# A change to a kernel

A Trainium2 kernel in raw Bass. Each change is traced through the code before it is run; then its result is given, and at the end why.

## The inputs

From the reference program:

~~~python
kernel_name = 'mk_flamingo_gated_d2_seqx_r4_7173f2'
~~~

The reference program's inputs, by name, type and shape:

~~~text
x: float32 [16, 128, 256]
ctx_1024: float32 [16, 128, 256]
mask_Bx1xS2_bk0: bool [16, 1, 128]
g_xattn: float32 [2]
g_ffn: float32 [2]
L0_ffn_Wg: float32 [256, 8]
L0_ffn_W_in: float32 [8, 256, 1024]
L0_ffn_W_out: float32 [8, 512, 256]
L1_xattn_Wq: float32 [256, 256]
L1_xattn_bq: float32 [256]
L1_xattn_Wk: float32 [256, 256]
L1_xattn_bk: float32 [256]
L1_xattn_Wv: float32 [256, 256]
L1_xattn_bv: float32 [256]
L1_ffn_gate_w: float32 [8, 256]
L1_ffn_w1: float32 [8, 256, 1024]
L1_ffn_w2: float32 [8, 1024, 256]
~~~

## The kernel

This version passes the check below. Parts that the changes do not touch are left out, as marked.

~~~python
import math
from contextlib import ExitStack
import numpy as np
import concourse.bass as bass
from concourse import mybir
ALU = mybir.AluOpType
ACT = mybir.ActivationFunctionType
AX = mybir.AxisListType
F32 = mybir.dt.float32
F32R = mybir.dt.float32r
BF16 = mybir.dt.bfloat16
F16 = mybir.dt.float16
# ... lines 13 to 15 left out
P = 128
NB, S, D = 16, 128, 256
T = NB * S
DC = D // P
E, K = 8, 2
QB = 4
NQ = NB // QB
# ... lines 23 to 26 left out
CAP = math.ceil(K * T / E * 1.25)
CT = CAP // P
# ... lines 29 to 33 left out
NA = max(TILES0, 2 * PAIRS1)
# ... lines 35 to 39 left out
PIECES = 4
# ... lines 41 to 58 left out
MAP_BLOCKS = 2
# ... lines 60 to 79 left out
def build(nc, x, ctxt, mask, g_xattn, g_ffn, wg0, w_in, w_out, wq, bq, wk, bk, wvT, wv, bvc, bv, wg1T, w1, w2, cf_d, out):
    with ExitStack() as ctx:
        def sb(name, shape, dt=F32):
            return ctx.enter_context(nc.sbuf_tensor(name, shape, dt))
        def sem(name):
            return ctx.enter_context(nc.semaphore(name))
# ... lines 86 to 94 left out
        vv = sb("vv", [P, NB, D])
        xn = sb("xn", [P, 2, QB, D])
        xT = sb("xT", [P, DC, QN])
        h1 = flat(cT_all[:, :, :])[:, 0:GROUPS * 512]
# ... lines 99 to 103 left out
        hhi, hlo = (sb(n, [P, FB0 * CAP], F32R) for n in ("hhi", "hlo"))
        mask_at = flat(cx[:, 0:QB, :]).bitcast(BF16)
        qT = flat(cx[:, 2 * QB:3 * QB, :]).rearrange("p (c n) -> p c n", c=DC)
# ... lines 107 to 113 stand in the diff
        bqbk = sb("bqbk", [P, DC])
        q_bias = sb("q_bias", [P, DC])
# ... lines 116 to 122 stand in the diff
        tg = sb("tg", [P, 4])
        tg2 = sb("tg2", [P, 1])
        sums = sb("sums", [P, 2, QB])
# ... lines 126 to 163 left out
        def context_at(q):
            return cT_all[:, :, q * QN:(q + 1) * QN]
# ... lines 166 to 173 left out
        PA, PB, PC, PD = psum("PA"), psum("PB"), psum("PC"), psum("PD")
# ... lines 175 to 177 left out
        wvg_psum = PA[:, 0, 0:(DC + 1) * E]
        def c(name):
            return cf[:, CF[name][0]:CF[name][1]]
        ident, decay = c("ident"), c("decay")
        before, ones_b = (cb[:, a:b] for a, b in (CB["before"], CB["ones"]))
# ... lines 183 to 198 left out
        def yk(q, k):
            return ((ys[:, 0:QB, :], ys[:, QB:2 * QB, :]),
                    (xg[:, 2 * CT - QB:2 * CT, :], ring[:, 0:QB * D].rearrange("p (b d) -> p b d", b=QB)))[q % 2][k]
        cf_in, cb_ready, g_in, small_in, mask_in = (sem(n) for n in (
            "cf_in", "cb_ready", "g_in", "small_in", "mask_in"))
        x_in = [sem(f"x_in{q}") for q in range(NQ)]
        ctx_in = [sem(f"ctx_in{q}") for q in range(NQ)]
# ... lines 206 to 212 stand in the diff
        var_ready, sd_ready = sem("var_ready"), sem("sd_ready")
        mean_ready, square_ready = sem("mean_ready"), sem("square_ready")
        ln_ready, root2_ready = sem("ln_ready"), sem("root2_ready")
# ... lines 216 to 227 left out
        win_in, wout_in = [[sem(f"{n}{layer}") for layer in (0, 1)] for n in ("win_in", "wout_in")]
        win_hi, win_lo, wout_hi, wout_lo = [[sem(f"{n}{layer}") for layer in (0, 1)] for n in (
            "win_hi", "win_lo", "wout_hi", "wout_lo")]
        g0_in = [sem(f"g0_in{s}") for s in range(2 * CT)]
        s0_out = [sem(f"s0_out{s}") for s in range(2 * CT)]
        xt0_done, xt0_hi, xt0_lo, hid0_done, gelu_done, hid0_used, h0_hi, h0_lo = (sem(n) for n in (
            "xt0_done", "xt0_hi", "xt0_lo", "hid0_done", "gelu_done", "hid0_used", "h0_hi", "h0_lo"))
        y0_done, y0_evac, ys0_free = sem("y0_done"), sem("y0_evac"), sem("ys0_free")
# ... lines 236 to 252 left out
        EV1 = {at: k + 1 for k, at in enumerate((
            ("cT", 0), ("v", 0), ("xT", 0), ("s", 0), ("w", 0), ("xT", 1), ("xT", 2), ("xT", 3), ("wv", 0),
            ("cT", 1), ("v", 1), ("cT", 2), ("cT", 3), ("v", 2), ("v", 3)))}
# ... lines 256 to 262 stand in the diff
            return context_at(NQ - 1) if q % 2 else xT[:, :, :]
# ... lines 264 to 270 stand in the diff
                if 0 <= q < NQ:
                    EV2[n, q] = len(EV2) + 1
        VAR, COEF, XN = {}, {}, {}
# ... lines 274 to 292 left out
        def piece_in(w, n):
# ... lines 294 to 300 left out
        def y1_at(par, t):
            return (PC, PD)[par][:, t, :]
# ... lines 303 to 308 left out
        def _(sp):
            for q in range(NQ):
                sp.dma_start(xs[:, q * QB:(q + 1) * QB, :],
                             x[q * QB:(q + 1) * QB].rearrange("b p d -> p b d")).then_inc(x_in[q], 16)
                if q == 0:
                    sp.dma_start(cf[:, :], cf_d).then_inc(cf_in, 16)
                sp.dma_start(cx[:, q * QB:(q + 1) * QB, :],
                             ctxt[q * QB:(q + 1) * QB].rearrange("b p d -> p b d")).then_inc(ctx_in[q], 16)
                if q == 0:
# ... lines 318 to 324 stand in the diff
                    for n, w in enumerate((wg0, wg1T)):
                        sp.dma_start(wg[:, n, :, 0:E], w.rearrange("(c p) e -> p c e", p=P)).then_inc(small_in, 16)
            sp.dma_start(wv_rows, wv.rearrange("(c p) d -> p c d", p=P)).then_inc(wv_in, 16)
            sp.dma_start(mask8[:, :], mask.rearrange("b o s -> (b o s)").partition_broadcast(P)).then_inc(mask_in, 16)
            def load(layer, wanted, first):
                src, n = ((w_in_v, w_out_v), (w1_v, w2_v))[layer][1 - first], (DC, (FB0, FB1)[layer])[1 - first]
                dst = raw[:, 0:WIN] if first else raw[:, WIN:WIN + (WOUT0, WOUT1)[layer]]
                sp.dma_start(dst.rearrange("p (c f) -> p c f", c=n), src[wanted])\
                    .then_inc((win_in if first else wout_in)[layer], 16)
            load(0, 0, False)
            sp.wait_ge(zero_ready, 1)
            for n in range(K * NQ):
                sp.dma_start(tiles(y_rows, n * QN, QB), ys[:, 0:QB, :]).then_inc(zero_out, 16)
            for q in range(NQ):
                if q == NQ - 1:
                    sp.wait_ge(ret_done, NQ)
                    load(0, 0, True)
                sp.wait_ge(xn_ready, XN[1, q])
                sp.dma_start(tiles(xn_rows[0], q * QN, QB), xn[:, q % 2]).then_inc(xn_out0[q % 2], 16)
            sp.wait_ge(xt0_done, PAIRS)
            for e in range(1, E):
                for hi, lo, first in ((win_hi[0], win_lo[0], True), (wout_hi[0], wout_lo[0], False)):
                    sp.wait_ge(hi, 2 * e)
                    sp.wait_ge(lo, 2 * e)
                    load(0, e, first)
            def fetch(q):
                for k in range(K):
                    sp.dma_start(yk(q, k), tiles(y_rows, k * T + q * QN, QB)).then_inc(y_in[q], 16)
            for hi, lo, first in ((win_hi[0], win_lo[0], True), (wout_hi[0], wout_lo[0], False)):
                sp.wait_ge(hi, 2 * E)
                sp.wait_ge(lo, 2 * E)
                load(1, 0, first)
            for s in range(2 * CT):
                sp.wait_ge(s0_out[s], 16 * E // 2)
            for q in range(NQ):
                if q >= 2:
                    sp.wait_ge(yk_used, q - 1)
                fetch(q)
            for q in range(NQ):
                sp.wait_ge(pv_used, q + 1)
                sp.dma_start(tiles(out, q * QN, QB), xs[:, q * QB:(q + 1) * QB, :]).then_inc(base_out, 16)
                if q == NQ - 1:
                    sp.wait_ge(gate_rows_ready, 1)
                    sp.dma_start(tiles(xn_rows[1], 0, NB)[:, :, D:DG], gate_rows[:, :, :]).then_inc(gate_out, 16)
                sp.wait_ge(xn_ready, XN[3, q])
                sp.dma_start(tiles(xn_rows[1], q * QN, QB)[:, :, 0:D], xn[:, xn3(q)]).then_inc(xn_out1[xn3(q)], 16)
            sp.wait_ge(tab_ready, 1)
            with sp.Fori(0, PAIRS1) as j:
                changes = sp.value_load(tabi[0:1, TAB_LANDED, bass.ds(j, 1)], min_val=0, max_val=16 * (E + 1))
                with sp.If(changes > 0):
# ... lines 375 to 377 left out
                    for hi, lo, first in ((win_hi[1], win_lo[1], True), (wout_hi[1], wout_lo[1], False)):
                        sp.wait_ge(hi, need)
                        sp.wait_ge(lo, need)
                        load(1, e, first)
        @block.gpsimd
        def _(pool):
            pool.memset(ys[:, 0:QB, :], 0.0).then_inc(zero_ready, 1)
            for t in range(NQ):
# ... lines 386 to 390 left out
                if t == 0:
                    pool.wait_ge(cf_in, 16)
                    pool.wait_ge(small_in, 16 * 9)
                    pool.tensor_tensor(bqbk[:, :], bqk[:, 0, :], bqk[:, 1, :], ALU.mult).then_inc(wide_ready, 1)
                    for k in range(DC):
# ... lines 396 to 402 stand in the diff
            def gather0(e, behind=None):
                for t in range(CT):
                    s = (e % 2) * CT + t
                    if behind is not None:
                        pool.wait_ge(hid0_done, behind * STEPS0 + t + 2)
                    pool.indirect_dma_start(xg[:, s, :], None, xn_rows[0].ap(), bass.IndirectOffsetOnAxis(
                        ap=row_x[:, e % E * CT + t:e % E * CT + t + 1], axis=0)).then_inc(g0_in[s], 16)
                    if behind in (0, 1) and t < QB:
                        value_bias(behind * QB + t)
            def scatter0(e):
                for t in range(CT):
                    s = (e % 2) * CT + t
                    pool.wait_ge(y0_evac, 2 + e * CT + t + 1)
                    pool.indirect_dma_start(y_rows.ap(), bass.IndirectOffsetOnAxis(
                        ap=row_y[:, e * CT + t:e * CT + t + 1], axis=0), ys[:, s, :], None).then_inc(s0_out[s], 16)
                    if e >= 1:
                        pool.wait_ge(s0_out[s - CT if s >= CT else s + CT], 16 * ((e + 1) // 2))
                        pool.sem_inc(ys0_free, 1)
# ... lines 421 to 432 left out
            def share(q):
                pool.wait_ge(y_in[q], 32)
                n = q * QB + QB - 1
                rows = [yk(q, k)[:, QB - 1, :] for k in range(K)]
                for k in range(K):
                    ins = pool.tensor_tensor(rows[k], rows[k], gates[:, k * NB + n:k * NB + n + 1]
                                             .broadcast_to([P, D]), ALU.mult)
                for k in range(K):
                    ins.then_inc(pool_chain, 1)
                    pool.wait_ge(pool_chain, (q - 1) * K + k + 1)
# ... lines 443 to 449 stand in the diff
            early, last = slice(0, NB - QB), slice(NB - QB, NB)
            pool.wait_ge(chosen_ready, 1)
            pool.tensor_tensor(rr[:, 0, early], top[:, early, 1], top[:, early, 0], ALU.subtract)\
# ... lines 453 to 475 left out
            def gate1(p):
                for j in (2 * p, 2 * p + 1):
# ... lines 478 to 483 left out
                    pool.tensor_tensor(at, at, at_row[:, D:D + 1], ALU.add).then_inc(slot_gate_ready, 1)
# ... lines 485 to 519 left out
        def _(act):
# ... lines 521 to 533 left out
            def normalise(n, q, dst):
                act.wait_ge(coef_ready, COEF[n, q])
                for b in range(QB):
                    ins = act.activation(dst[:, b, :], xs[:, q * QB + b, :], ACT.Identity,
                                         scale=rstd[:, place(n, q), b:b + 1], bias=nmr[:, place(n, q), b:b + 1])
                ins.then_inc(xn_ready if n else xn0_ready, 1)
            def context_out(q):
                act.wait_ge(evac_ready, EV1["cT", q])
                act.activation(context_at(q), turned_at(q)[:, :, :], ACT.Copy).then_inc(evac_done, 1)
            def sums_out():
                act.wait_ge(evac_ready, EV1["s", 0])
                act.activation(flat(wg_mean[:, :, :]), wg_sum, ACT.Copy, scale=-1.0 / D).then_inc(evac_done, 1)
            def weights_out():
                act.wait_ge(evac_ready, EV1["w", 0])
                for k in range(DC):
                    act.activation(wqkT[:, k, :], PD[:, 1 - k, 0:D], ACT.Copy)
                    act.activation(q_bias[:, k:k + 1], q_bias_psum[k], ACT.Copy)
                    act.activation(wg[:, 1, k, E:E + 1], key_bias_psum[k], ACT.Copy, scale=SCALE)
                act.activation(row_term[:, :], row_term_psum, ACT.Copy, scale=SCALE).then_inc(evac_done, 1)
            def values_out(q):
                act.wait_ge(evac_ready, EV1["v", q])
                act.activation(flat(vv[:, q * QB:(q + 1) * QB, :]), flat(values_at(q)[:, :, :]), ACT.Copy)\
                    .then_inc(evac_done, 1)
            def rows_out(q):
                act.wait_ge(evac_ready, EV1["xT", q])
# ... lines 559 to 565 stand in the diff
                normalise(1, q, xn[:, q % 2])
            root(0, 0)
            normalise(0, 0, xn0[0])
            context_out(0)
# ... lines 570 to 592 left out
            def win0(e, k):
                act.wait_ge(win_in[0], e * 16 + 16)
                act.activation(whi[:, k * 2 * F0:(k + 1) * 2 * F0], raw[:, k * 2 * F0:(k + 1) * 2 * F0], ACT.Copy)\
                    .then_inc(win_hi[0], 1)
            def wout0(e, k):
                act.wait_ge(wout_in[0], e * 16 + 16)
                act.activation(whi[:, wout_half(k)], raw[:, wout_half(k)], ACT.Copy).then_inc(wout_hi[0], 1)
            def xt0(e, pair):
                act.wait_ge(xt0_done, e * PAIRS + pair + 1)
                act.activation(pair_at(xhi, pair), bank0(pair), ACT.Copy).then_inc(xt0_hi, 1)
            def hid0(e, first=False):
                for s in range(STEPS0 + 1):
# ... lines 605 to 611 left out
                    if s >= 1:
                        act.wait_ge(hid0_used, e * STEPS0 + s + 2)
                        act.activation(hid_at(hhi, s - 1), ga[:, (s - 1) % 4, :], ACT.Copy).then_inc(h0_hi, 1)
                    if s in (2, 4) and not first:
                        wout0(e, s // 2 - 1)
            def evac0(par, e, tiles_now):
                for t in tiles_now:
                    act.wait_ge(y0_done, e * CT + t + 1)
                    act.wait_ge(ys0_free, e * CT + t + 1)
                    act.activation(ys[:, par * CT + t, :], PD[:, (par * CT + t) % 2, 0:D], ACT.Copy)\
                        .then_inc(y0_evac, 1)
# ... lines 623 to 637 left out
            act.sem_inc(y0_evac, 2)
# ... lines 639 to 643 left out
            with act.Fori(0, E // 2 - 1) as i:
                for par in (1, 0):
                    e = i * 2 + 2 - par
# ... lines 647 to 661 stand in the diff
            def queries_out(q):
                act.wait_ge(evac2_ready, EV2["qT", q])
                for k in range(DC):
                    ins = act.activation(qT[:, k, :], PB[:, k, :], ACT.Identity, bias=q_bias[:, k:k + 1])
                ins.then_inc(evac2_done, 1)
            def exponents(q):
                act.wait_ge(sc_ready, q + 1)
                for b in range(QB):
                    ins = act.activation(prb[:, b, :], scores_at(q)[:, b * S:(b + 1) * S], ACT.Exp,
                                         bias=att[:, q % 2, 1, b:b + 1], scale=SCALE,
                                         accum_out=att[:, q % 2, 2, b:b + 1])
                ins.then_inc(exp_done, 1)
            def shares_turned(q):
                act.wait_ge(evac2_ready, EV2["pT", q])
                act.activation(pT[:, :, :], PA[:, 1, :].rearrange("p (b s) -> p b s", b=QB), ACT.Copy)\
                    .then_inc(evac2_done, 1)
            def last_norm(q):
# ... lines 679 to 684 stand in the diff
                rows_turned(t)
                if t >= 1:
                    exponents(t - 1)
# ... lines 688 to 702 left out
            def row_sums(q):
# ... lines 704 to 706 left out
                act.activation(mv[:, m, :, 0], sums[:, n - 1, :], ACT.Copy, scale=-1.0 / D).then_inc(mean_ready, 1)
                act.wait_ge(mean_ready, n)
                for b in range(QB):
                    ins = act.activation(junk[:, b, :], xs[:, q * QB + b, :], ACT.Square,
                                         bias=mv[:, m, b, 0:1], accum_out=mv[:, m, b, 1:2])
                ins.then_inc(square_ready, 1)
# ... lines 713 to 722 left out
            for b in range(QB):
                ins = act.activation(rr[:, 1, early + b:early + b + 1], rr[:, 0, early + b:early + b + 1], ACT.Exp,
# ... lines 725 to 805 left out
        def _(dve):
            links = [0]
            def link(ins):
                links[0] += 1
                ins.then_inc(chain, 1)
                dve.wait_ge(chain, links[0])
            def norm_stats(n, q):
                for b in range(QB):
                    ins = dve.bn_stats(stats[:, b, :], xs[:, q * QB + b, :])
                link(ins)
                for b in range(QB):
                    ins = dve.bn_aggr(mv[:, place(n, q), b, :], stats[:, b, :])
# ... lines 818 to 824 left out
            def best_two(src, tiles):
                for b in tiles:
                    ins = dve.max(top[:, b, :], src[:, b, :])
                link(ins)
                for b in tiles:
                    ins = dve.max_index(topi[:, b, :], top[:, b, :], src[:, b, :])
# ... lines 831 to 879 left out
            link(dve.tensor_copy(cb[:, :], cf[:, CF["before"][0]:CF["ones"][1]]))
# ... lines 881 to 891 left out
            def one_hots(layer):
# ... lines 893 to 896 left out
                dve.sem_inc(oh_ready, 1)
                link(dve.tensor_tensor_scan(flat(cum[:, :, :]), c("reset"), flat(oh[:, :, :]), 0.0, ALU.mult, ALU.add))
                dve.sem_inc(cum_ready, 1)
# ... lines 900 to 913 left out
            def turned_slots(layer):
# ... lines 915 to 917 left out
                dve.sem_inc(rows_ready, 1)
            slot, real = (PD[:, 0, 128 + n * NA:128 + (n + 1) * NA] for n in range(MAP_BLOCKS))
            def maps(layer, high_slot):
                dve.tensor_tensor(oha, high_slot.unsqueeze(2).broadcast_to([P, NG, NA]),
                                  c("iota_a").unsqueeze(1).broadcast_to([P, NG, NA]), ALU.is_equal)\
# ... lines 923 to 926 left out
                for n in range(MAP_PARTS):
                    at = slice(n * NG // MAP_PARTS, (n + 1) * NG // MAP_PARTS)
                    dve.tensor_tensor(ohb[:, at, :], smi[:, 1, at].unsqueeze(2).broadcast_to([P, NG // MAP_PARTS, P]),
                                      c("iota").unsqueeze(1).broadcast_to([P, NG // MAP_PARTS, P]), ALU.is_equal)\
                        .then_inc(map_ready, 1)
# ... lines 932 to 938 stand in the diff
            pick()
            link(dve.tensor_scalar(sm[:, 1, :], smi[:, 0, :], float(CAP), float(64), ALU.is_ge, ALU.mult))
            link(dve.scalar_tensor_tensor(sm[:, 2, :], eidx[:, :], float(CT), smi[:, 2, :], ALU.mult, ALU.add))
            link(dve.tensor_tensor(sm[:, 3, :], sm[:, 1, :], sm[:, 2, :], ALU.add))
            dve.wait_ge(zero_out, 16 * K * NQ)
            maps(0, sm[:, 3, :])
            link(dve.tensor_tensor(lg[:, :, :], lg[:, :, :], top[:, :, 0:1].broadcast_to([P, NB, E]), ALU.subtract))
            of_token = root_of(1)
            link(dve.tensor_tensor(lg[:, :, :], lg[:, :, :], of_token.unsqueeze(2).broadcast_to([P, NB, E]), ALU.mult))
            link(dve.tensor_tensor(rr[:, 0, :], top[:, :, 1], top[:, :, 0], ALU.subtract))
            link(dve.tensor_tensor(rr[:, 0, :], rr[:, 0, :], of_token, ALU.mult))
            dve.sem_inc(e_arg, 1)
            value_gates(0)
# ... lines 952 to 957 left out
            dve.sem_inc(target0_ready, 1)
            def gates0():
# ... lines 960 to 964 left out
                for k, p in enumerate((rr[:, 3, :], rr[:, 1, :])):
                    ins = dve.tensor_tensor(sm[:, 5, k * NB:(k + 1) * NB], p, sm[:, 4, k * NB:(k + 1) * NB], ALU.mult)
# ... lines 967 to 971 left out
                for k in range(K):
                    ins = dve.tensor_tensor(gates[:, k * NB:(k + 1) * NB], sm[:, 5, k * NB:(k + 1) * NB],
# ... lines 974 to 1017 left out
            dve.sem_inc(h0_lo, 4)
            dve.sem_inc(ys0_free, 2 * CT)
# ... lines 1020 to 1022 left out
            dve.sem_inc(hid0_used, 2)
# ... lines 1024 to 1036 left out
            def split1(before_it, hi_done, done, piece, now=range(PIECES)):
                for n in now:
                    dve.wait_ge(hi_done, before_it + n + 1)
                    low(piece(wlo, n), piece(raw, n), piece(whi, n)).then_inc(done, 1)
            def combine(q):
                dve.wait_ge(y_in[q], 32)
                for k in range(K):
                    for b in range(QB - 1 if q else QB):
                        n = q * QB + b
                        ins = dve.scalar_tensor_tensor(xs[:, n, :], yk(q, k)[:, b, :],
                                                       gates[:, k * NB + n:k * NB + n + 1], xs[:, n, :],
                                                       ALU.mult, ALU.add)
                    link(ins)
                if q:
# ... lines 1051 to 1062 stand in the diff
                quad = slice(q * QB, (q + 1) * QB)
                link(dve.tensor_tensor(lg[:, quad, :], logits[:, quad, 0:E],
                                       sd[:, place(2, q), :].unsqueeze(2).broadcast_to([P, QB, E]), ALU.mult))
                link(dve.tensor_tensor(part_lg[:, :, :], mixed[:, quad, :],
                                       att[:, q % 2, 3, :].unsqueeze(2).broadcast_to([P, QB, E]), ALU.mult))
                dve.sem_inc(lg_used, 1)
                link(dve.tensor_tensor(lg[:, quad, :], lg[:, quad, :], part_lg[:, :, :], ALU.add))
            def attended(q):
                dve.wait_ge(pv_done, q + 1)
                for b in range(QB):
                    xb = xs[:, q * QB + b, :]
                    n = q - NQ + 2
                    ins = dve.scalar_tensor_tensor(xb, PC[:, b // 2, (b % 2) * D:(b % 2 + 1) * D],
                                                   att[:, q % 2, 3, b:b + 1], xb, ALU.mult, ALU.add,
                                                   accum_out=sums[:, n, b:b + 1] if n >= 0 else None)
                link(ins)
                dve.sem_inc(pv_used, 1)
            def row_terms(q):
                dve.wait_ge(a_done, q + 1)
                link(dve.tensor_scalar(att[:, q % 2, 4, :], logits[:, q * QB:(q + 1) * QB, E], row_term[:, 0:1], None,
                                       ALU.add))
                dve.sem_inc(row_read, 1)
            def highest(q):
# ... lines 1086 to 1088 left out
                link(dve.scalar_tensor_tensor(of[:, 5, :], of[:, 0, :], SCALE, of[:, 4, :], ALU.mult, ALU.add))
                link(dve.scalar_tensor_tensor(of[:, 1, :], of[:, 5, :], -1.0, of[:, 4, :], ALU.mult, ALU.add))
                dve.sem_inc(sc_ready, 1)
# ... lines 1092 to 1094 left out
                link(dve.tensor_scalar(att[:, q % 2, 3, :], att[:, q % 2, 3, :], tg[:, 1:2], None, ALU.mult))
            def chosen(q):
                best_two(lg, range(q * QB, (q + 1) * QB))
            def joined(q):
# ... lines 1099 to 1115 stand in the diff
                highest(t)
                if t >= 1:
                    shares(t - 1)
# ... lines 1119 to 1132 left out
            dve.sem_inc(chosen_ready, 1)
# ... lines 1134 to 1254 left out
        def _(pe):
            def turn(src, dst=PB):
                for k in range(DC):
                    for b in range(QB):
                        mm = pe.transpose(dst[:, k, b * P:(b + 1) * P], src[:, b, k * P:(k + 1) * P], ident)
                return mm
            def product(dst, lhs, rhs):
                for k, (a, b) in enumerate(zip(lhs, rhs)):
                    mm = pe.matmul(dst, a, b, start=(k == 0), stop=(k == len(lhs) - 1))
                return mm
            def router(layer, q):
# ... lines 1266 to 1273 left out
                for b in range(QB):
                    mm = product(dst[:, b * wide:(b + 1) * wide], [src[:, k, b * P:(b + 1) * P] for k in range(DC)],
# ... lines 1276 to 1283 left out
            def retention(q):
# ... lines 1285 to 1289 left out
                for n in range(2):
                    mm = pe.matmul(retained_at(q)[:, n, :], decay, flat(cx2[:, q % 2, 2 * n:2 * n + 2, :]), start=True, stop=True)
# ... lines 1292 to 1294 left out
            def weights(k):
# ... lines 1296 to 1300 left out
                else:
                    pe.wait_ge(evac_done, EV1["s", 0])
                product(q_bias_psum[k], [w_k[:, m, at] for m in range(DC)], [bqk[:, 0, m:m + 1] for m in range(DC)])
                product(key_bias_psum[k], [w_q[:, m, at] for m in range(DC)], [bqk[:, 1, m:m + 1] for m in range(DC)])
                mm = product(PD[:, 1 - k, 0:D], [w_q[:, m, at] for m in range(DC)], [w_k[:, m, :] for m in range(DC)])
                if k == DC - 1:
                    mm.then_inc(evac_ready, 1)
            def value_weights():
# ... lines 1309 to 1315 left out
                product(wvg_psum[:, DC * E:(DC + 1) * E], [bv_wide[:, m, :] for m in range(DC)],
                        [wg[:, 1, m, 0:E] for m in range(DC)]).then_inc(evac_ready, 1)
            def context(q):
                pe.wait_ge(ctx_in[q], 16)
                if q >= 1:
                    pe.wait_ge(evac_done, EV1["xT", NQ - 1] if q == 1 else EV1["v", 1])
                turn(cx[:, q * QB:(q + 1) * QB, :], turned_at(q)).then_inc(evac_ready, 1)
            def rows(q):
                pe.wait_ge(x1_ready, q + 1)
                pe.wait_ge(evac_done, EV1["xT", q - 1] if q else EV1["cT", 0])
                turn(xs[:, q * QB:(q + 1) * QB, :]).then_inc(evac_ready, 1)
            def values(q):
                pe.wait_ge(evac_done, EV1["cT", q])
                if q == 0:
                    pe.wait_ge(small_in, 16 * 9)
                cT = context_at(q)
# ... lines 1332 to 1338 stand in the diff
                if q >= 2:
                    pe.wait_ge(ret_used, NQ)
# ... lines 1341 to 1352 stand in the diff
            context(0)
            busy(4)
            values(0)
# ... lines 1356 to 1364 left out
            busy(5, PA)
# ... lines 1366 to 1373 left out
            def ranks(layer):
# ... lines 1375 to 1379 left out
                pe.matmul(PD[:, 1, 0:E * NG], ones_b, flat(cum[:, :, :]), start=False, stop=True).then_inc(rank_done, 1)
            def invert(layer):
                pe.wait_ge(slot_ready, layer + 1)
                for g in range(NG):
                    if g % (NG // MAP_PARTS) == 0:
                        pe.wait_ge(map_ready, layer * MAP_PARTS + g // (NG // MAP_PARTS) + 1)
                    mm = pe.matmul(PD[:, 0, 128:128 + MAP_BLOCKS * NA], ohb[:, g, :], rhs_a[:, g, :], start=(g == 0),
                                   stop=(g == NG - 1))
                mm.then_inc(map_done, 1)
# ... lines 1389 to 1397 left out
            def exact(dst, lhs_hi, lhs_lo, rhs_hi, rhs_lo, first=True, last=True):
                n = len(lhs_hi)
                for k in range(n):
                    for a, b in ((lhs_hi, rhs_hi), (lhs_hi, rhs_lo), (lhs_lo, rhs_hi)):
                        mm = pe.matmul(dst, a[k], b[k], start=(first and k == 0 and a is lhs_hi and b is rhs_hi),
                                       stop=(last and k == n - 1 and a is lhs_lo))
                return mm
            def xt0(i, par, e, pair, filler=0):
                if pair == 2:
                    pe.wait_ge(xt0_lo, e * PAIRS + 1)
                for t in tiles_of(pair):
                    s = par * CT + t
                    pe.wait_ge(g0_in[s], i * 16 + 16)
                    for k in range(DC):
                        mm = pe.transpose(bank0(pair)[:, t - tiles_of(pair)[0], k, :], xg[:, s, k * P:(k + 1) * P], ident)
# ... lines 1413 to 1415 left out
            def hid0(i, par, e, width, steps_now):
                for s in steps_now:
# ... lines 1418 to 1422 left out
                    for n in range(2):
                        col = n * F0 + fb * P
                        for k in range(DC):
                            if s == 0 and n == 0:
                                pe.wait_ge(win_lo[0], e * DC + k + 1)
                            mm = exact((PA, PC)[s % 2][:, n, 0:width],
# ... lines 1429 to 1432 left out
            def out0(par, e, width, tiles_now):
                for t in tiles_now:
# ... lines 1435 to 1437 left out
                    pe.wait_ge(y0_evac, e * CT + t + 1)
# ... lines 1439 to 1446 left out
            def expert0(i, par, e):
# ... lines 1448 to 1463 left out
                output(range(1, CT))
# ... lines 1465 to 1467 left out
            with pe.Fori(0, E // 2) as i:
                for par in range(2):
                    expert0(i, par, i * 2 + par)
# ... lines 1471 to 1486 stand in the diff
            def queries(t):
                pe.wait_ge(evac2_done, EV2["xT2", t])
                for m in range(DC):
                    mm = product(PB[:, m, :], [wqkT[:, k, m * P:(m + 1) * P] for k in range(DC)],
                                 [xT[:, k, :] for k in range(DC)])
                mm.then_inc(evac2_ready, 1)
            def shares_turned(q):
                pe.wait_ge(exp_done, q + 1)
                if q >= 1:
                    pe.wait_ge(evac2_done, EV2["pT", q - 1])
                for b in range(QB):
                    mm = pe.transpose(PA[:, 1, b * S:(b + 1) * S], prb[:, b, :], ident)
# ... lines 1499 to 1506 stand in the diff
                pe.matmul(scores_at(t), ident16[:, :], mask_at[:, t * QN:(t + 1) * QN], start=True, stop=False)
                pe.wait_ge(evac2_done, EV2["qT", t])
                for b in range(QB):
                    for k in range(DC):
                        mm = pe.matmul(scores_at(t)[:, b * S:(b + 1) * S], qT[:, k, b * P:(b + 1) * P],
                                       cT[:, k, b * P:(b + 1) * P], start=False,
                                       stop=(b == QB - 1 and k == DC - 1))
                mm.then_inc(sc_done, 1)
            def mixed(q):
# ... lines 1516 to 1518 left out
                for b in range(QB):
                    n = NB * (E + 1) + (q * QB + b) * E
                    mm = pe.matmul(PD[:, 0, n:n + E], pT[:, b, :], vg[:, q * QB + b, :], start=True, stop=True)
                mm.then_inc(lg_done, 1)
            def attended(q):
                if q >= 1:
                    pe.wait_ge(pv_used, q)
                else:
                    pe.wait_ge(v_ready, NQ)
                for b in range(QB):
                    mm = pe.matmul(PC[:, b // 2, (b % 2) * D:(b % 2 + 1) * D], pT[:, b, :], vv[:, q * QB + b, :],
                                   start=True, stop=True)
                mm.then_inc(pv_done, 1)
            for t in range(NQ):
                rows_turned(t)
# ... lines 1534 to 1552 left out
            def xt1(i, par, p, filler=0):
                pe.wait_ge(xt1_lo, p + 1)
                for t in range(2):
# ... lines 1556 to 1559 left out
                    for k in range(DC):
                        mm = pe.transpose(PB[:, par, k * WIDE1 + t * P:k * WIDE1 + (t + 1) * P],
                                          xg1[s][:, k * P:(k + 1) * P], ident)
                mm.then_inc(xt1_done, 1)
            def hid1(par, p, g):
                if g == 0:
                    pe.wait_ge(xt1_lo, p + 3)
                pe.wait_ge(win_lo[1], (p + 1) * PIECES + g + 1)
                pe.wait_ge(silu_done, p * GROUPS + g + 1)
                for n in range(2):
                    f = 2 * g + n
                    mm = exact(PA[:, g % 2, n * WIDE1:(n + 1) * WIDE1],
# ... lines 1572 to 1574 left out
            def out1(par, p, g):
# ... lines 1576 to 1579 left out
                for t in range(2):
                    for n in range(2):
# ... lines 1582 to 1585 left out
                        mm = pe.matmul(y1_at(par, t)[:, 0:D], hlo[:, a:a + P], whi[:, at], start=False,
# ... lines 1587 to 1615 left out
def flat(ap):
    return ap.rearrange("p a b -> p (a b)")
# ... lines 1618 to 1645 left out
~~~

## The check

Each version is built for the chip and then run in the instruction-level simulator with its race detector on. The run must end, and the outputs must be finite and agree with the reference within bounds. A version can fail by a data race, a semaphore race, a deadlock, NaN or inf, wrong values, a read of memory that it has not written, or a refusal by the build. The simulator fills memory that was never written with NaN and refuses most reads of bytes that still belong to an earlier tile.

## Change 1, to the kernel above

~~~diff
--- before.py
+++ after.py
@@ -107,7 +107,8 @@
         xg = sb("xg", [P, 2 * CT, D])
         ys = sb("ys", [P, 2 * CT, D])
         mask8 = sb("mask8", [P, NB * S], U8)
-        wqkv = sb("wqkv", [P, 3, DC, D])
+        wqkv = sb("wqkv", [P, 2, DC, D])
+        wvx = sb("wvx", [P, DC, D + E])
         bqk = sb("bqk", [P, 3, DC])
         bvb = sb("bvb", [P, D])
         wg = sb("wg", [P, 2, DC, E + 1])
@@ -116,7 +117,7 @@
         row_term = sb("row_term", [P, 1])
         ident16 = sb("ident16", [P, P], BF16)
         wg_mean = sb("wg_mean", [P, 2, E])
-        wvg = sb("wvg", [P, DC + 1, E])
+        vg_bias = sb("vg_bias", [P, E])
         vg = sb("vg", [P, NB, E])
         part_lg = sb("part_lg", [P, QB, E])
         gts = sb("gts", [P, 4])
@@ -206,7 +207,7 @@
         zero_ready, zero_out = sem("zero_ready"), sem("zero_out")
         sq_ready, ret_done, ret_used = sem("sq_ready"), sem("ret_done"), sem("ret_used")
         evac_ready, evac_done = sem("evac_ready"), sem("evac_done")
-        v_ready = sem("v_ready")
+        v_ready, last_values_out = sem("v_ready"), sem("last_values_out")
         a_done, row_read = sem("a_done"), sem("row_read")
         wv_in, wg_ready, x1_ready, vg_done, vg_ready = (sem(n) for n in (
             "wv_in", "wg_ready", "x1_ready", "vg_done", "vg_ready"))
@@ -256,7 +257,9 @@
         def retained_at(q):
             return PC if q == NQ - 1 else PA
         def values_at(q):
-            return PB if q == 2 else PC
+            return PC
+        def value_banks(q):
+            return (PA, PB) if q % 2 else (PC, PD)
         def turned_at(q):
             return PA if q == NQ - 1 else PB
         def rows_at(q):
@@ -264,7 +267,7 @@
         def logits_at(q):
             return (PD, PC)[q // 2][:, q % 2, 0:QB * E]
         def vg_at(q):
-            return (PA, PD)[q // 2][:, q % 2, 0:QB * E]
+            return PA[:, q % 2, 0:QB * E]
         EV2 = {}
         for t in range(NQ + 1):
             for n, q in (("xT2", t), ("qT", t), ("pT", t - 1)):
@@ -318,7 +321,8 @@
                     sp.dma_start(gts[:, 0:2], g_xattn.partition_broadcast(P)).then_inc(g_in, 16)
                     sp.dma_start(gts[:, 2:4], g_ffn.partition_broadcast(P)).then_inc(g_in, 16)
                     for n, w in enumerate((wq, wk, wvT)):
-                        sp.dma_start(wqkv[:, n, :, :], w.rearrange("(c p) d -> p c d", p=P)).then_inc(small_in, 16)
+                        sp.dma_start(wqkv[:, n, :, :] if n < 2 else wvx[:, :, 0:D],
+                         w.rearrange("(c p) d -> p c d", p=P)).then_inc(small_in, 16)
                     for n, b in enumerate((bq, bk, bvc)):
                         sp.dma_start(bqk[:, n, :], b).then_inc(small_in, 16)
                     sp.dma_start(bvb[:, :], bv.partition_broadcast(P)).then_inc(small_in, 16)
@@ -396,7 +400,10 @@
                         pool.tensor_tensor(bv_wide[:, k, :], c("ones"), bqk[:, 2, k:k + 1].broadcast_to([P, P]),
                                            ALU.mult).then_inc(wide_ready, 1)
             def value_bias(n):
-                pool.wait_ge(evac_done, EV1["v", n // QB])
+                if n < 2 * QB:
+                    pool.wait_ge(evac_done, EV1["v", n // QB])
+                else:
+                    pool.wait_ge(last_values_out, 1)
                 ins = pool.tensor_tensor(vv[:, n, :], vv[:, n, :], bvb[:, :], ALU.add)
                 if n % QB == QB - 1:
                     ins.then_inc(v_ready, 1)
@@ -443,7 +450,10 @@
                     ins = pool.tensor_tensor(xs[:, n, :], xs[:, n, :], rows[k], ALU.add)
                 ins.then_inc(share_done, 1)
             pool.wait_ge(gates_ready, 1)
-            for q in range(1, NQ):
+            share(1)
+            for n in range(3 * QB, 4 * QB):
+                value_bias(n)
+            for q in range(2, NQ):
                 share(q)
             pool.drain()
             gate_step = (NQ - 1) * K + 1
@@ -559,7 +569,8 @@
                 act.activation(rows_at(q), PB[:, :, :], ACT.Copy).then_inc(evac_done, 1)
             def value_weights_out():
                 act.wait_ge(evac_ready, EV1["wv", 0])
-                act.activation(flat(wvg[:, :, :]), wvg_psum, ACT.Copy).then_inc(evac_done, 1)
+                act.activation(wvx[:, :, D:D + E], wvg_psum[:, 0:DC * E].rearrange("p (c e) -> p c e", e=E), ACT.Copy)
+                act.activation(vg_bias[:, :], wvg_psum[:, DC * E:(DC + 1) * E], ACT.Copy).then_inc(evac_done, 1)
             def normalise1(q):
                 if q >= 2:
                     act.wait_ge(xn_out0[q % 2], 16 * (q // 2))
@@ -647,15 +658,17 @@
                     hid0(e)
                     out0(par, e)
             hid0(E - 1)
-            evac0(1, E - 1, range(CT))
-            context_out(2)
-            context_out(3)
-            act.preload_act_table_set("natural_log_exp_and_others")
             def split1(arrived, count, done, piece, now=range(PIECES)):
                 act.wait_ge(arrived, count)
                 for n in now:
                     act.activation(piece(whi, n), piece(raw, n), ACT.Copy).then_inc(done, 1)
-            split1(win_in[1], 16, win_hi[1], piece_in)
+            for t in range(CT):
+                evac0(1, E - 1, [t])
+                if t < PIECES:
+                    split1(win_in[1], 16, win_hi[1], piece_in, (t,))
+            context_out(2)
+            context_out(3)
+            act.preload_act_table_set("natural_log_exp_and_others")
             def rows_turned(q):
                 act.wait_ge(evac2_ready, EV2["xT2", q])
                 act.activation(xT[:, :, :], PB[:, :, :], ACT.Copy).then_inc(evac2_done, 1)
@@ -679,6 +692,12 @@
                 if q >= 2:
                     act.wait_ge(xn_out1[xn3(q)], 16)
                 normalise(3, q, xn[:, xn3(q)])
+            def last_values(q):
+                act.wait_ge(evac_ready, EV1["v", q])
+                for n in range(2):
+                    ins = act.activation(vv[:, q * QB + 2 * n:q * QB + 2 * n + 2, :], value_banks(q)[n][:, :, 0:D], ACT.Copy)
+                ins.then_inc(last_values_out, 1)
+            last_values(NQ - 1)
             root(2, 0)
             normalise(2, 0, xn[:, 0])
             for t in range(NQ - 1):
@@ -932,7 +951,16 @@
             def value_gates(q):
                 dve.wait_ge(vg_done, q + 1)
                 link(dve.tensor_tensor(vg[:, q * QB:(q + 1) * QB, :], vg_at(q).rearrange("p (b e) -> p b e", e=E),
-                                       wvg[:, DC:DC + 1, :].broadcast_to([P, QB, E]), ALU.add))
+                                       vg_bias[:, :].unsqueeze(1).broadcast_to([P, QB, E]), ALU.add))
+                dve.sem_inc(vg_ready, 1)
+            def wide_gates(q):
+                dve.wait_ge(evac_ready, EV1["v", q])
+                if q == NQ - 1:
+                    dve.wait_ge(last_values_out, 1)
+                for n in range(2):
+                    ins = dve.tensor_tensor(vg[:, q * QB + 2 * n:q * QB + 2 * n + 2, :], value_banks(q)[n][:, :, D:D + E],
+                                            vg_bias[:, :].unsqueeze(1).broadcast_to([P, 2, E]), ALU.add)
+                link(ins)
                 dve.sem_inc(vg_ready, 1)
             one_hots(0)
             dve.wait_ge(rank_done, 1)
@@ -1051,12 +1079,12 @@
                     dve.wait_ge(share_done, q)
             masks()
             split1(0, win_hi[1], win_lo[1], piece_in)
-            value_gates(2)
+            wide_gates(2)
             def values_joined(q):
-                dve.wait_ge(evac_ready, EV1["v", q])
-                dve.tensor_tensor(vv[:, q * QB:(q + 1) * QB, :],
-                                  flat(values_at(q)[:, :, :]).rearrange("p (b d) -> p b d", b=QB),
-                                  bvb[:, :].unsqueeze(1).broadcast_to([P, QB, D]), ALU.add).then_inc(v_ready, 1)
+                for n in range(2):
+                    ins = dve.tensor_tensor(vv[:, q * QB + 2 * n:q * QB + 2 * n + 2, :], value_banks(q)[n][:, :, 0:D],
+                                            bvb[:, :].unsqueeze(1).broadcast_to([P, 2, D]), ALU.add)
+                ins.then_inc(v_ready, 1)
             def mixed_logits(q):
                 dve.wait_ge(lg_done, NQ + q + 1)
                 dve.wait_ge(root2_ready, q + 1)
@@ -1099,17 +1127,15 @@
                 combine(q)
                 dve.sem_inc(yk_used, 1)
                 norm_stats(2, q)
+            values_joined(2)
             joined(0)
-            value_gates(3)
-            values_joined(2)
+            wide_gates(3)
             coefs(2, 0)
             for t in range(NQ - 1):
                 joined(t + 1)
                 if t >= 2:
                     attended(t - 2)
                 coefs(2, t + 1)
-                if t == 0:
-                    values_joined(3)
                 row_terms(t)
                 if t >= 2:
                     norm_stats(3, t - 2)
@@ -1332,7 +1358,14 @@
                 for b in range(QB):
                     mm = product(values_at(q)[:, b // 2, (b % 2) * D:(b % 2 + 1) * D],
                                  [cT[:, k, b * P:(b + 1) * P] for k in range(DC)],
-                                 [wqkv[:, 2, k, :] for k in range(DC)])
+                                 [wvx[:, k, 0:D] for k in range(DC)])
+                mm.then_inc(evac_ready, 1)
+            def wide_values(q):
+                pe.wait_ge(evac_done, EV1["cT", q])
+                cT = context_at(q)
+                for b in range(QB):
+                    mm = product(value_banks(q)[b // 2][:, b % 2, 0:D + E],
+                                 [cT[:, k, b * P:(b + 1) * P] for k in range(DC)], [wvx[:, k, :] for k in range(DC)])
                 mm.then_inc(evac_ready, 1)
             def rows_router(q):
                 pe.wait_ge(evac_done, max(EV1["xT", q], EV1["w", 0]))
@@ -1341,12 +1374,10 @@
                 router(0, q)
             def value_gates(q, tiles_now=range(QB)):
                 pe.wait_ge(evac_done, max(EV1["cT", q], EV1["wv", 0]))
-                if q >= 2:
-                    pe.wait_ge(y0_evac, 2 + E * CT)
                 cT = context_at(q)
                 for b in tiles_now:
                     mm = product(vg_at(q)[:, b * E:(b + 1) * E], [cT[:, k, b * P:(b + 1) * P] for k in range(DC)],
-                                 [wvg[:, k, :] for k in range(DC)])
+                                 [wvx[:, k, D:D + E] for k in range(DC)])
                 if QB - 1 in tiles_now:
                     mm.then_inc(vg_done, 1)
             retention(0)
@@ -1471,16 +1502,18 @@
             pe.wait_ge(hid0_used, E * STEPS0 + 2)
             context(2)
             context(3)
-            value_gates(2)
-            value_gates(3)
-            values(2)
-            values(3)
-            for n in range(16):
-                pe.matmul(PA[:, 0, 0:P], ident, decay, start=True, stop=True)
+            pe.wait_ge(y0_evac, 2 + E * CT)
+            wide_values(2)
+            wide_values(3)
+            pe.wait_ge(v_ready, 3)
+            pe.wait_ge(vg_ready, 3)
+            for n in range(32):
+                pe.matmul(PC[:, 0, 0:P], ident, decay, start=True, stop=True)
             def rows_turned(t):
                 pe.wait_ge(xn_ready, XN[2, t])
                 if t == 0:
-                    pe.wait_ge(v_ready, NQ - 1)
+                    pe.wait_ge(last_values_out, 1)
+                    pe.wait_ge(vg_ready, NQ)
                 else:
                     pe.wait_ge(evac2_done, EV2["qT", t - 1])
                 turn(xn[:, 0]).then_inc(evac2_ready, 1)
@@ -1499,8 +1532,6 @@
                 mm.then_inc(evac2_ready, 1)
             def scores(t):
                 pe.wait_ge(pad_ready, 2)
-                if t == 1:
-                    pe.wait_ge(vg_ready, NQ)
                 if t >= 2:
                     pe.wait_ge(exp_done, t - 1)
                 cT = context_at(t)
~~~

### Trace

1. Hunks in order.
   - `wqkv` shrinks to 2 blocks. `wvx` [P, 2, 264] is new.
   - `wvg` becomes `vg_bias` [P, 8].
   - Semaphore `last_values_out` is new.
   - `values_at` is always PC. `value_banks` gives (PC, PD) for even q and (PA, PB) for odd q. `vg_at` is always PA.
   - SP: `wvT` lands in `wvx[:, :, 0:D]`.
   - Pool: `value_bias` for n >= 8 waits `last_values_out`. `share(1)` is followed by `value_bias(12..15)`, then shares 2 and 3.
   - ACT: `value_weights_out` writes two places. Layer 1's `split1` is interleaved with the last `evac0`, ahead of `context_out(2)` and `context_out(3)`. `last_values(3)` is new.
   - DVE: `value_gates` uses `vg_bias`. `wide_gates` is new and replaces `value_gates(2)` and `value_gates(3)`. `values_joined(2)` moves before `joined(0)`. `values_joined(3)` is gone.
   - PE: `wide_values(2)` and `wide_values(3)` replace values and gates. Waits on `v_ready` 3 and `vg_ready` 3 precede 32 filler matmuls into PC bank 0. `rows_turned(0)` waits `last_values_out` 1 and `vg_ready` 4. The `vg_ready` wait in `scores(1)` is gone.

2. Space. `wqkv` falls from 6144 to 4096 bytes, `wvx` adds 2112, and `wvg` at 96 becomes 32. Net: -2048 + 2112 - 64 = 0 bytes.

3. Are all bytes of `wvx` written before use? Columns 0:256 come by DMA. `small_in` is still 3+3+1+2 = 9 transfers, and `values(0)` waits 16*9. Columns 256:264 come from `wvx[:, :, D:D + E]` in `value_weights_out`, whose second activation increments `evac_done` to 9. The Trainium skill's PSUM page states that the ScalarE queue is strict FIFO, but that page does not equate order with completion. `value_gates` for q 0 and 1 waits `max(EV1["cT", q], EV1["wv", 0])`. `wide_values(2)` waits 12, which comes after many further ACT instructions. `vg_bias` is written by the activation that carries the increment, and DVE reaches it through `vg_done`. Closed.

4. Shapes. `product` into `value_banks(q)[b // 2][:, b % 2, 0:D + E]` writes 264 fp32, which is 1056 bytes in a 2048-byte bank. Each b of a quad has its own bank: for q=2 b=0,1 use PC banks 0,1 and b=2,3 use PD banks 0,1. For q=3 they are PA and PB. Each start=True therefore clears bits in a bank holding no open group. DVE's adds have one PSUM input and one SBUF input. ACT writes fp32 to SBUF. All are legal.

5. EV1 counts: v1=11, cT2=12, cT3=13, v2=14, v3=15. PE produces `context(2)`, `context(3)`, `wide_values(2)`, `wide_values(3)` in that order, so `evac_ready` reaches 12, 13, 14, 15. `evac_done` ends at 13 because `last_values` uses its own semaphore. No printed wait asks `evac_done` for 14 or 15: `value_bias` with n >= 8 was diverted. Closed.

6. Are the banks free for the wide writes? PD was read by `evac0`, and `pe.wait_ge(y0_evac, 2 + E * CT)` = 42 covers all 40 tiles. PB is read by `context_out(2)`, whose increment is 12, and PA by `context_out(3)`, whose increment is 13. `wide_values(3)` waits 13. PC held hidden sums, and `hid0_used` E*STEPS0+2 comes before. Closed as far as printed.

7. Could the ACT reorder deadlock or overwrite? ACT evacuates tile 0, then waits `win_in[1]` 16. SP issues that load after `win_hi[0]` and `win_lo[0]` reach 16, both from expert 7's split, which precedes its hidden matmuls. Neither needs tiles 1 to 4 evacuated. The new writes to `whi` follow `y0_done` of expert 7 tile 0, and every matmul reading win weights was issued before it. The skill states that MATMULs start and complete in program order. `piece_in`'s body is left out. Closed on the printed lines.

8. ACT against DVE on PA and PB: `wide_gates(3)` waits `last_values_out` 1 before reading PA and PB columns 256:264, so those two reads cannot collide. `rows_turned(0)` writes PB after `last_values_out` 1 and `vg_ready` 4, so both readers are finished.

9. Who increments `v_ready`? Pool does, for quads 0 and 1, in `gather0`. DVE does in `values_joined(2)`. Pool does again in `value_bias(15)`. Before the change the third and fourth both came from DVE, in its order. Now they come from two engines. Which one meets `pe.wait_ge(v_ready, 3)`?

10. Does Pool's third increment follow DVE's? Pool's path is `gates_ready` 1, then `share(1)` with `y_in[1]` 32, then `last_values_out` 1, then four adds.
    - `gates_ready`: `combine(0)` needs the gates and comes directly after `values_joined(2)`, so the gates are computed earlier and give no order after it.
    - `y_in[1]`: SP's `fetch(1)` waits `yk_used` only for q >= 2, so it needs only the scatters and expert 7's splits.
    - `last_values_out`: ACT waits `evac_ready` 15, which PE gives after `wide_values(3)`. PE reaches that without any DVE join.
    No link runs from `values_joined(2)` to Pool's increment.

11. Does PE's wait precede Pool's increment? Nothing in Pool's path waits on something PE does after `pe.wait_ge(v_ready, 3)`. The three parties are concurrent. From v_ready=2, either DVE's quad 2 or Pool's quad 3 makes it 3.

12. Does the neighbouring `pe.wait_ge(vg_ready, 3)` repair it? The third `vg_ready` is from `wide_gates(2)`, which DVE executes before `values_joined(2)`. It covers the gate columns only. If Pool supplies the third `v_ready`, the filler `pe.matmul(PC[:, 0, 0:P], ...)` overwrites columns that `values_joined(2)` still has to read from PC bank 0, and can collide in that bank. If DVE supplies it, the bytes are safe, yet Pool's increment still floats against the wait.

13. `attended(0)` waits `v_ready` NQ = 4, the full total, so it has no ambiguity. `vg_ready` comes from DVE alone. `last_values_out` has one increment.

14. Ranking. Operands, space and the other bank hand-overs hold. The ambiguous wait of `v_ready` 3 exists on every schedule, since Pool's and DVE's increments are unordered. The overwrite of PC occurs only if Pool is earlier, which is less likely, since it must first wait for fetched rows and a share while DVE has only a few instructions. The forecast is a semaphore race at `pe.wait_ge(v_ready, 3)`, with the PC data race as its consequence.

Verdict before the run: it fails with a semaphore race (chance of passing: 13 in 100).

### Result

The version failed with a semaphore race.

~~~text
SemaphoreRace: Pool (I-707) increments semaphore 120:v_ready from 3 to 4 and is not ordered after PE (I-6049)'s wait for it >= 3, which can be met by DVE (I-3370) (incremented it to 3) and also by this update: on hardware the wait may pass after either.
~~~

## Trying a fix

Steps 9 to 12 found it: I-6049 is `pe.wait_ge(v_ready, 3)`, I-3370 `values_joined(2)` and I-707 the `value_bias(15)` increment from 3 to 4. The repair must order I-707 after DVE's; a Pool wait on the same count does so without another semaphore.

~~~diff
--- before.py
+++ after.py
@@ -452,4 +452,5 @@
             pool.wait_ge(gates_ready, 1)
             share(1)
+            pool.wait_ge(v_ready, 3)
             for n in range(3 * QB, 4 * QB):
                 value_bias(n)
~~~

Pool holds its last increment until its own two and DVE's one have arrived, so only those three can meet PE's wait, and the total of 4 for `attended(0)` stays. A deadlock is the new risk, but `values_joined(2)` precedes every `combine`, and the first `share_done` comes from the completed `share(1)`. A fault later in the run, hidden so far, or one in left-out lines is the remaining doubt. Chance of passing: 84 in 100.

The patched version passed the check.

The pass confirms that Pool's wait removes the reported race and hangs nothing in the simulator; the patched version was not run on a chip. It is a cure: the join of quad 2 now comes before Pool's last increment. The "must" before the run was too strict: an increment ordered after PE's wait would be safe as well. The wait also holds the adds of quad 3 behind that join, an overlap given up. Shares 2 and 3 were behind it already, since `fetch(2)` and `fetch(3)` wait for `yk_used`, which DVE first raises after `combine(0)`. Placed just before `value_bias(15)`, it would free the first three adds.

## Why change 1 failed

The rule behind the message is this: an increment that could also meet a wait must be ordered after that wait, or after the increments that the wait counted. Before the change DVE joined quads 2 and 3 in that order, so 3 meant quad 2.

A chip could be harmed if Pool came first (not run): the Trainium skill's PSUM page makes a TensorE write beside a VectorE read of one bank and quadrant a `PSUM_COLLISION`.

The trace in hindsight. The forecast was right, and steps 9 to 11 decided it. These counts hold on recounting: 0 bytes net growth, nine `small_in` transfers, `EV1` 11 to 15, `y0_evac` 42, final `v_ready` 4. Step 7 leaves `piece_in` open, step 6 holds only as far as printed, and step 10 infers the place of `gates_ready` from what `combine` reads. Step 14's claim that Pool is less likely to be early is a guess; the failing run shows only DVE first. The overwrite of step 12 was not seen; in the patched version Pool cannot supply the third increment, so the filler follows DVE's join.

To carry over. When a change moves one producer of a counted semaphore to another engine, or adds a wait for an intermediate count, check whether every later increment is ordered after that wait or after the increments it counts. A count such as 3 of 4 shows that a particular buffer is ready only if that buffer's increment is sure to be among the first three.
